# A change to a kernel

A Trainium2 kernel in raw Bass. Each change is traced through the code before it is run; then its result is given, and at the end why.

## The inputs

From the reference program:

~~~python
kernel_name = 'mk_adj_resnorm_d4_adj_r2_b1f5b5'
~~~

The reference program's inputs, by name, type and shape:

~~~text
x: float32 [128, 128, 128]
adj: float32 [128, 128, 128]
nodemask: float32 [128, 128]
L0_gnn_W: float32 [128, 128]
L0_gnn_bias: float32 [128]
L0_gnn_prelu_a: float32 []
L1_gnn_weight: float32 [128, 128]
L1_gnn_bias: float32 [128]
L2_gnn_weight: float32 [5, 128, 128]
L2_gnn_w_ih: float32 [384, 128]
L2_gnn_w_hh: float32 [384, 128]
L2_gnn_b_ih: float32 [384]
L2_gnn_b_hh: float32 [384]
L3_gnn_W1: float32 [5, 128, 256]
L3_gnn_b1: float32 [5, 256]
L3_gnn_W2: float32 [5, 256, 128]
L3_gnn_b2: float32 [5, 128]
L3_gnn_fusion_w: float32 [5]
~~~

## The kernel

This version passes the check below. Parts that the changes do not touch are left out, as marked.

~~~python
from contextlib import ExitStack
import concourse.bass as bass
from concourse import mybir
ALU = mybir.AluOpType
ACT = mybir.ActivationFunctionType
F32 = mybir.dt.float32
BF16 = mybir.dt.bfloat16
F16 = mybir.dt.float16
AX_X = mybir.AxisListType.X
P = 128
EPS = 1e-5
RUNS = [[(0, 25)], [(0, 9)], [(0, 1), (9, 6)], [(6, 3), (12, 3)], [(3, 3), (9, 3)]]
# ... lines 13 to 19 left out
def graph_stack_kernel(nc, x, adj, nodemask, w0, bias0, prelu_a, w1, bias1, gw, w_ih, w_hh,
                       b_ih, b_hh, l3_w1, l3_b1, l3_w2, l3_b2, fusion_w, out):
    B, N, D = x.shape
    L = gw.shape[0]
    G4 = 4
    STEPS_A = B // G4
# ... lines 26 to 31 left out
    ALONE, PIECES = 8, 5
# ... lines 33 to 35 left out
    GC = 16
# ... lines 37 to 52 left out
    with ctx:
        def sem(name):
            return ctx.enter_context(nc.semaphore(name))
        def sb(name, shape, dt=F32, scope=ctx):
            return scope.enter_context(nc.sbuf_tensor(name, shape, dt))
        x2 = sb("x2", [P, B * D])
# ... lines 59 to 61 left out
        alpha = sb("alpha", [P, 1])
# ... lines 63 to 73 left out
        minus = sb("minus", [P, GC])
# ... lines 75 to 83 left out
        psum = ctx.enter_context(nc.psum_tensor("psum", [P, 8 * 512], F32))
        bank = [psum[:, i * 512:(i + 1) * 512] for i in range(8)]
# ... lines 86 to 90 left out
        def part(shape, dt=F32):
# ... lines 92 to 125 left out
        X3 = [sb(f"x3q{i}", [P, QUADS * D]) for i in range(2)]
# ... lines 127 to 133 left out
        prep = pieces(shared, prep0)
        sc_raw = prep((2 * 3 + L) * P)
        wT = prep((3 + L) * P)
        mask_sb = prep(P)
        bias_in = [prep(D) for i in range(2)]
        bias_rest = [prep(D // 2).bitcast(BF16) for i in range(2)]
        prep = pieces(X3[0])
        ones_row = prep(P, rows=1)
        small = prep(P, rows=SMALL)
        w_max, w_min, w_abs = prep(2 * 3 + L), prep(2 * 3 + L), prep(2 * 3 + L)
# ... lines 144 to 150 stand in the diff
        cmp_a = v2[:, 0:sum(SQ)]
# ... lines 152 to 158 stand in the diff
        X1 = [tile(G4 * D) for i in range(4)]
        YT1 = tile(G4 * N)
        WS1 = [tile(G4 * D) for i in range(2)]
        bias_kn = [tile(G4 * D // 2).bitcast(BF16)[0:BIAS_K, :] for i in range(2)]
# ... lines 163 to 165 left out
        MV0, MV1 = [tile(G4 * 2) for i in range(2)], [tile(G4 * 2) for i in range(2)]
        NM1 = [tile(G4) for i in range(2)]
        VE0, VE1 = tile(G4), tile(G4)
        RS0, RS1 = [tile(G4) for i in range(2)], [tile(G4) for i in range(2)]
        assert QUADS * D == G4 * D and N == D
        YB = [sb(f"yb{s}", [P, G4 * D]) for s in range(STREAMS)]
# ... lines 172 to 184 left out
        w_bias = sem("w_bias")
# ... lines 186 to 201 left out
        l3_ld = sem("l3_ld")
        a_ld = [sem(f"a_ld{i}") for i in range(4)]
        a_tadj = sem("a_tadj")
# ... lines 205 to 211 stand in the diff
        a_nmn, a_nm1 = sem("a_nmn"), sem("a_nm1")
        a_x1, a_x2 = sem("a_x1"), sem("a_x2")
        b_lda = [sem(f"b_lda{p}") for p in range(2)]
        b_tr = [sem(f"b_tr{p}") for p in range(2)]
        b_a16, b_sxh, b_sxl, b_h0 = sem("b_a16"), sem("b_sxh"), sem("b_sxl"), sem("b_h0")
# ... lines 217 to 261 left out
        def gth(x):
            l, s, it = x
            return it * STREAMS + (s + 1)
# ... lines 265 to 276 left out
        def halves(t):
            w = G4 * D
            return t[:, 0:w], t[:, w:2 * w]
        def of_group(t, x):
# ... lines 281 to 287 stand in the diff
                first = TURN + 4 + k * REST
                for j in range(first, min(first + REST, TURN + LAST_LAG)):
                    slot(lambda lag: item(j - lag, ROUNDS - 1), (ROUNDS - 1) * TURN + j)
            for k in range(STEPS_C + 2):
# ... lines 292 to 294 left out
                else:
                    step(k, has, rest)
# ... lines 297 to 304 left out
        def by_group(lo, g):
            second = 0 < g < NG - 1
            c = GC * (OFFS[g] - NODES) if second else GC * NODES if g else 0
            return bank[lo + second][:, c:c + GC * SIZES[g]]
# ... lines 309 to 312 left out
        def cols(t, i):
            return t[:, i * P:(i + 1) * P]
# ... lines 315 to 317 left out
        def _(sp):
            def load_a(k):
                if k >= 4:
                    sp.wait_ge(a_xu, k - 3)
                m = k % 4
                sp.dma_start(v4(ADJ[m][:, :]), adj_nm[:, k * G4:(k + 1) * G4, :]).then_inc(a_ld[m], 16)
                sp.dma_start(v4(X0[m][:, :]), x_nm[:, k * G4:(k + 1) * G4, :]).then_inc(a_ld[m], 16)
            load_a(0)
            for i, b in enumerate((bias0, bias1)):
                sp.dma_start(bias_in[i][0:BIAS_K, :], b.partition_broadcast(BIAS_K)).then_inc(w_ld_bias, 16)
            sp.dma_start(alpha[:, :], prelu_a.partition_broadcast(P)).then_inc(w_ld_bias, 16)
# ... lines 329 to 335 left out
            load_a(1)
# ... lines 337 to 341 left out
            load_a(2)
            sp.dma_start(w1_sb[:, :], w1).then_inc(w_ld_w1, 16)
            sp.dma_start(fw[:, :], fusion_w.partition_broadcast(P)).then_inc(w_ld_fw, 16)
            load_a(3)
# ... lines 346 to 355 stand in the diff
                load_a(k)
            n2v = n2[:, :].rearrange("p (q c) -> p q c", c=2 * SLOTS)
# ... lines 358 to 372 left out
            def load_blocks(t):
                if t == AN_AT:
                    sp.wait_ge(l3_v, L3_AN)
# ... lines 376 to 392 left out
            def load_v(i):
                g = i // 2
                if i == 0:
                    sp.wait_ge(l3_v, L3_AN)
# ... lines 397 to 408 left out
            def store_rest(it):
                x = (L - 1, STREAMS - 1, it)
                sp.wait_ge(b_x3, gth(x))
                sp.wait_ge(b_x3h, gth(x))
                g0, g1 = it * STREAMS * G4, (it + 1) * STREAMS * G4
                for lo, hi in ((ROWS_LO, N), (NODES, ROWS_LO)):
                    sp.dma_start(out_nm[lo:hi, g0:g1, :],
                                 x2[lo:hi, g0 * D:g1 * D].rearrange("p (g d) -> p g d", d=D)).then_inc(b_out, 16)
            def slot_b(at, t):
                x = at(-1)
                if x and x[0] == 0 and x[1] < 2:
                    sp.wait_ge(b_a16, gth(x))
                    load_b(x[1] + 2, x[2])
                x = at(0)
                if x:
                    l, s, it = x
                    p = s % 2
                    if l == 2 and s < 2 and not (isinstance(it, int) and it == ROUNDS - 1):
                        sp.wait_ge(b_a16, gth(x) + 2)
                        load_b(s, it + 1)
                    if l == 0 and nth(x) > 2:
                        sp.wait_ge(b_sxl, gth(x))
# ... lines 431 to 447 left out
                if x and x[0] == L - 1:
                    l, s, it = x
                    p = s % 2
                    sp.wait_ge(b_fl, gth(x))
# ... lines 452 to 479 left out
        def _(pool):
# ... lines 481 to 486 left out
            nc.gpsimd.memset(minus[:, :], -1.0).then_inc(w_consts, 1)
# ... lines 488 to 494 left out
            def rstd(mv, ve, rs, n, s_mv, at, s_ve, s_rs):
                pool.wait_ge(s_mv, at)
                nc.gpsimd.tensor_tensor(ve[:, :], mv.rearrange("p (s t) -> p s t", t=2)[:, :, 1],
# ... lines 498 to 539 stand in the diff
                    if i == 0:
                        pool.wait_ge(l3_v, L3_DEG)
                    c0, c1 = i * 4, min(i * 4 + 4, SLOTS)
                    nc.gpsimd.tensor_tensor(dinv[:, c0:c1], deg[:, c0:c1], half[:, 0:c1 - c0], ALU.pow)\
                      .then_inc(l3_pow, 1)
            def zeros(t):
                w = B * SLOTS // ZERO_PARTS
                if 0 <= t - ZERO_M2 < ZERO_POOL:
                    part = t - ZERO_M2
                    if part == 0:
                        pool.wait_ge(a_x1, STEPS_A)
                    nc.gpsimd.memset(m2[:, part * w:(part + 1) * w], 0.0).then_inc(m2_zero, 1)
                if 0 <= t - ZERO_N2 < ZERO_POOL:
                    part = t - ZERO_N2
                    if part == 0:
                        pool.wait_ge(a_x2, STEPS_A)
                    nc.gpsimd.memset(n2[:, part * w:(part + 1) * w], 0.0).then_inc(n2_zero, 1)
            def slot_b(at, t):
                x = at(0)
                if x and x[0] > 0:
                    l, s, it = x
                    pool.wait_ge(b_hth, late(x))
                    nc.gpsimd.tensor_tensor(HT_LO[s % 2], HT[s][:, :], HT_HI[s % 2], ALU.subtract).then_inc(b_htl, 1)
                x = at(16)
                if x and x[0] == L - 1:
                    l, s, it = x
                    wait_apart(pool, b_ym, gth(x))
                    nc.gpsimd.tensor_tensor(YB[s][:, :], YB[s][:, :], of_group(x2, x), ALU.add).then_inc(b_y, 1)
                x = at(4)
                if x and x[0] == L - 1:
                    l, s, it = x
                    hi, lo = halves(FTP[s % 2])
                    pool.wait_ge(b_fh, gth(x))
                    nc.gpsimd.tensor_tensor(lo, HT[s][:, :], hi, ALU.subtract).then_inc(b_fl, 1)
                x = at(13)
                if x and x[0] == L - 1:
                    l, s, it = x
                    wait_apart(pool, b_ye, gth(x))
                    nc.gpsimd.tensor_tensor(v4(YB[s][:, :]), v4(YB[s][:, :]),
                                            maskT[:, bass.ds(it * (STREAMS * G4) + s * G4, G4)].unsqueeze(2)
                                            .to_broadcast([P, G4, D]), ALU.mult).then_inc(b_ym, 1)
                x = at(1)
                if x and x[0] == 0:
# ... lines 583 to 585 left out
                    nc.gpsimd.tensor_tensor(HT[s][:, :], HT_HI[s % 2], HT_LO[s % 2], ALU.add).then_inc(b_h0, 1)
                x = at(7)
                if x and x[0] == L - 1:
# ... lines 589 to 593 left out
                    nc.gpsimd.tensor_tensor(YB[s][:, :], hi, lo, ALU.add).then_inc(b_ye, 1)
# ... lines 595 to 600 left out
                if x:
# ... lines 602 to 605 left out
                    if l == 0:
                        pool.wait_ge(b_h0, gth(x))
                    nc.gpsimd.tensor_tensor(ZH[s % 2][:, :], ZW[s % 2][:, :], HT[s][:, :], ALU.mult).then_inc(b_zh, 1)
                x = at(19)
                if x and x[0] == L - 1:
                    l, s, it = x
                    pool.wait_ge(w_twice, 4)
                    pool.wait_ge(b_mv, gth(x))
                    nc.gpsimd.tensor_scalar(VEB[s][:, :], MVB[s][:, 1:2 * G4:2], twice_s[:, 0:1], twice_b[:, 0:1],
                                            ALU.mult, ALU.add).then_inc(b_ve, 1)
                    pool.wait_ge(b_ve, gth(x))
                    nc.gpsimd.tensor_tensor(RSB[s][:, :], VEB[s][:, :], half[:, 0:G4], ALU.pow).then_inc(b_rs, 1)
                    pool.wait_ge(b_rs, gth(x))
                    nc.gpsimd.tensor_tensor(NMB[s][:, :], MVB[s][:, 0:2 * G4:2], RSB[s][:, :], ALU.mult)\
                      .then_inc(b_nmn, 1)
                    pool.wait_ge(b_nmn, gth(x))
                    nc.gpsimd.tensor_tensor(NMB[s][:, :], NMB[s][:, :], minus[:, 0:G4], ALU.mult).then_inc(b_nm, 1)
            run_b(slot_b)
            def step_c(k, has, rest):
                if has(2):
                    pool.wait_ge(c_mvq, k - 1)
                    nc.gpsimd.tensor_tensor(VEQ[0:QN, :], MVQ[0:QN, 1:2 * QUADS:2], eps[0:QN, 0:QUADS], ALU.add)\
# ... lines 628 to 630 left out
                      .then_inc(c_rsq, 1)
                rest(k)
            run_c(step_c, slot_b)
# ... lines 634 to 656 stand in the diff
                if has(5):
                    wait_apart(act, a_nm1, k - 4)
                    p = (m - 5) % 2
                    for i in range(G4):
                        last = nc.scalar.activation(x2[:, bass.ds(((k - 5) * G4 + i) * D, D)],
                                                    cols(WS1[p], i), ACT.Identity,
                                                    bias=NM1[p][:, i:i + 1], scale=RS1[p][:, i:i + 1])
                    last.then_inc(a_x2, 1)
            def first_x():
                act.wait_ge(a_x2, 2)
                for s in range(2):
                    nc.scalar.activation(halves(X_OF[s])[0], of_group(x2, (0, s, 0)), ACT.Copy, scale=UP_H)\
                      .then_inc(b_sxh, 1)
            def message_weights(some):
                for l in some:
                    act.wait_ge(w_prod, l + 1)
                    nc.scalar.activation(wx_hi[:, l * GATE:(l + 1) * GATE], bank[5 + l % 3][:, 0:GATE], ACT.Copy)\
                      .then_inc(w_hi, 1)
            def weights(k):
                if k == 1:
                    act.wait_ge(w_tr, 1)
                    nc.scalar.activation(maskT[:, :], bank[5][:, 0:P], ACT.Copy, scale=1.0 / UP_H).then_inc(w_ev, 1)
                    nc.scalar.activation(smallT[:, :], bank[5][:, 2 * P:2 * P + SMALL], ACT.Copy).then_inc(w_ev, 1)
# ... lines 680 to 682 left out
                if k == 3:
                    act.wait_ge(w_tr, 2)
                    nc.scalar.activation(wT[:, 0:3 * P], bank[6][:, 0:3 * P], ACT.Copy).then_inc(w_ev, 1)
                    nc.scalar.activation(wT[:, 7 * P:8 * P], bank[6][:, 3 * P:4 * P], ACT.Copy).then_inc(w_ev, 1)
                    nc.scalar.activation(wT[:, 3 * P:7 * P], bank[5][:, :], ACT.Copy).then_inc(w_ev, 1)
                    nc.scalar.activation(wh_hi[:, :], bank[7][:, 0:3 * P], ACT.Copy).then_inc(w_hi, 1)
# ... lines 689 to 696 left out
            def apply_x2(g, some):
                p = g % 2
                wait_apart(act, a_nm1, g + 1)
                for i in some:
                    last = nc.scalar.activation(x2[:, (g * G4 + i) * D:(g * G4 + i + 1) * D], cols(WS1[p], i),
                                                ACT.Identity, bias=NM1[p][:, i:i + 1], scale=RS1[p][:, i:i + 1])
                if G4 - 1 in some:
                    last.then_inc(a_x2, 1)
            apply_x2(ALONE - 5, range(G4))
            def piece_a(part, k, m, has):
# ... lines 707 to 718 stand in the diff
                    nc.scalar.activation(ADJT[m][:, :], a_bank(3, k)[:, :], ACT.Copy).then_inc(a_adjT, 1)
                if part == 4 and has(0):
                    act.wait_ge(a_y0, k + 1)
                    nc.scalar.activation(YT0[:, :], a_bank(4, k)[:, :], ACT.Copy).then_inc(a_yT0, 1)
# ... lines 723 to 737 left out
            def slot_b(at, t):
                x = at(2)
                if x:
# ... lines 741 to 744 left out
                    nc.scalar.activation(PT_HI[s % 2][:, :], P_B, ACT.Copy, scale=UP_P / UP_H).then_inc(b_ph, 1)
# ... lines 746 to 754 left out
                if x and x[0] > 0:
# ... lines 756 to 760 left out
                    if l == 1 and s < 2:
                        act.wait_ge(b_h0, gth(x) + 2)
                    nc.scalar.activation(HT_HI[s % 2], HT[s][:, :], ACT.Copy).then_inc(b_hth, 1)
                x = at(4)
                if x and x[0] == L - 1:
                    l, s, it = x
                    if gth(x) == GROUPS - 1:
# ... lines 768 to 776 left out
                if x:
# ... lines 778 to 780 left out
                    nc.scalar.activation(RT[s % 2][:, :], R_B, ACT.Sigmoid,
                                         bias=brz[:, 0:1], scale=unscale[:, 0:1]).then_inc(b_r, 1)
                if a and a[0] in (2, 3) and a[3](4):
                    apply_x2(a[1] - 4, (0, 1) if a[0] == 2 else (2, 3))
# ... lines 785 to 796 stand in the diff
                if x and x[0] == L - 1:
                    l, s, it = x
                    wait_apart(act, b_nm, gth(x))
                    for i in range(G4 // 2):
                        last = nc.scalar.activation(
                            x2[:, bass.ds(it * (STREAMS * G4 * D) + (s * G4 + i) * D, D)], cols(YB[s], i),
                            ACT.Identity, bias=NMB[s][:, i:i + 1], scale=RSB[s][:, i:i + 1])
                    last.then_inc(b_x3h, 1)
                x = at(2)
                if x:
# ... lines 807 to 809 left out
                    nc.scalar.activation(ZW[s % 2][:, :], Z_B, ACT.Sigmoid,
                                         bias=brz[:, 1:2], scale=unscale[:, 1:2]).then_inc(b_z, 1)
# ... lines 812 to 814 left out
            def step_c(k, has, rest):
# ... lines 816 to 832 left out
                if has(1):
# ... lines 834 to 836 left out
                    for g in range(NG):
                        c = OFFS[g] - NODES
                        nc.scalar.activation(oa[:, :, :, c:c + SIZES[g]] if g else ov, slots2(2, g), ACT.Relu,
                                             bias=nwb2[:, g:g + 1], scale=nw[:, g:g + 1]).then_inc(c_ro, 1)
# ... lines 841 to 847 left out
        def _(dve):
# ... lines 849 to 857 left out
            def apply(dst, tile, mv, rs, n, s_rs, at, s_out):
                dve.wait_ge(s_rs, at)
                for i in range(n):
                    last = nc.vector.tensor_scalar(dst(i), tile[:, i * D:(i + 1) * D], mv[:, 2 * i:2 * i + 1],
                                                   rs[:, i:i + 1], ALU.subtract, ALU.mult)
                last.then_inc(s_out, 1)
# ... lines 864 to 899 left out
            def bias_parts(i):
                r0, r1, r2 = 0, BIAS_ROWS, 2 * BIAS_ROWS
                b, rest, kn = bias_in[i], bias_rest[i], bias_kn[i]
                def four(t, lo, hi):
                    return t[lo:hi, 0:D].unsqueeze(1).to_broadcast([hi - lo, G4, D])
                nc.vector.tensor_copy(v4(kn[r0:r1, :]), four(b, r0, r1)).then_inc(w_bias, 1)
                nc.vector.tensor_copy(rest[0:BIAS_K, :], b[0:BIAS_K, :]).then_inc(w_bias, 1)
                dve.wait_ge(w_bias, 7 * i + 2)
                nc.vector.tensor_tensor(b[0:BIAS_K, :], b[0:BIAS_K, :], rest[0:BIAS_K, :], ALU.subtract)\
                  .then_inc(w_bias, 1)
                dve.wait_ge(w_bias, 7 * i + 3)
                nc.vector.tensor_copy(v4(kn[r1:r2, :]), four(b, r1, r2)).then_inc(w_bias, 1)
                nc.vector.tensor_copy(rest[r2:BIAS_K, :], b[r2:BIAS_K, :]).then_inc(w_bias, 1)
                dve.wait_ge(w_bias, 7 * i + 5)
                nc.vector.tensor_tensor(v4(kn[r2:BIAS_K, :]), four(b, r2, BIAS_K), four(rest, r2, BIAS_K),
# ... lines 915 to 921 stand in the diff
                ins.then_inc(w_v, 1)
                dve.wait_ge(w_v, count[0])
# ... lines 924 to 928 left out
            def gate_biases():
                dve.wait_ge(w_ev, 2)
                link(nc.vector.tensor_tensor(brz[:, :], bih[:, 0:2], bhh[:, 0:2], ALU.add))
# ... lines 932 to 938 left out
            def message_weights(some):
                for l in some:
                    dve.wait_ge(w_hi, l + 2)
                    sl = slice(l * GATE, (l + 1) * GATE)
                    nc.vector.tensor_tensor(wx_lo[:, sl], bank[5 + l % 3][:, 0:GATE], wx_hi[:, sl],
                                            ALU.subtract).then_inc(w_lo, 1)
# ... lines 945 to 953 left out
            def normalised(i):
# ... lines 955 to 977 left out
                if i == 3:
# ... lines 979 to 981 left out
                    nc.vector.tensor_tensor(deg[:, :], deg[:, :], deg0[:, :], ALU.add).then_inc(l3_v, 1)
                    dve.wait_ge(l3_v, L3_DEG)
                    nc.vector.tensor_scalar(deg0[:, :], deg0[:, :], -1.0, 1.0, ALU.mult, ALU.add).then_inc(l3_v, 1)
                if i == L3_AGAIN:
                    dve.wait_ge(l3_v, 7)
                    dve.wait_ge(l3_pow, L3_POWS)
# ... lines 988 to 997 left out
                if i == L3_AGAIN + 4:
                    dve.wait_ge(l3_v, 11)
                    for g in range(NG):
                        d = dinv[:, OFFS[g]:OFFS[g] + SIZES[g]]
# ... lines 1002 to 1024 stand in the diff
                    p = (m - 3) % 2
                    norm(WS1[p], ST1, MV1[p], G4, a_w1, k - 2, a_bs1, a_mv1)
            def first_x():
                for s in range(2):
                    hi, lo = halves(X_OF[s])
                    dve.wait_ge(b_sxh, s + 1)
                    nc.vector.scalar_tensor_tensor(lo, of_group(x2, (0, s, 0)), UP_H, hi, ALU.mult, ALU.subtract)\
                      .then_inc(b_sxl, 1)
            def first_adjacency():
                for s in range(2):
                    dve.wait_ge(b_lda[s], 16)
                    nc.vector.tensor_scalar(A16[s][:, :], ADJR[s][:, :], 0.0, None, ALU.not_equal).then_inc(b_a16, 1)
            def weights(k):
# ... lines 1038 to 1046 left out
                if k == 4:
                    dve.wait_ge(w_hi, 1)
                    nc.vector.tensor_tensor(wh_lo[:, :], bank[7][:, 0:3 * P], wh_hi[:, :],
                                            ALU.subtract).then_inc(w_lo, 1)
                    message_weights((0, 1))
                if k == 5:
# ... lines 1053 to 1061 stand in the diff
                    p = m % 2
                    norm(WS1[p], ST1, MV1[p], G4, a_w1, k - 3, a_bs1, a_mv1)
# ... lines 1064 to 1089 stand in the diff
                    l, s, it = x
                    wait_apart(dve, b_y, gth(x))
                    for i in range(G4):
                        last = nc.vector.bn_stats(STB[s][:, 6 * i:6 * i + 6], cols(YB[s], i))
                    last.then_inc(b_bs, 1)
                x = at(22)
                if x and x[0] == L - 1:
                    l, s, it = x
                    wait_apart(dve, b_rs, gth(x))
                    for i in range(G4 // 2, G4):
                        last = nc.vector.tensor_scalar(
                            x2[:, bass.ds(it * (STREAMS * G4 * D) + (s * G4 + i) * D, D)], cols(YB[s], i),
                            MVB[s][:, 2 * i:2 * i + 1], RSB[s][:, i:i + 1], ALU.subtract, ALU.mult)
# ... lines 1103 to 1111 left out
                if x:
                    l, s, it = x
                    dve.wait_ge(b_z, nth(x))
                    dve.wait_ge(b_n, nth(x))
                    nc.vector.scalar_tensor_tensor(C_B, ZW[s % 2][:, :], 1.0, C_B, ALU.subtract, ALU.mult)\
                      .then_inc(b_q, 1)
# ... lines 1118 to 1124 stand in the diff
                    l, s, it = x
                    dve.wait_ge(b_r, nth(x))
                    dve.wait_ge(b_hn, nth(x))
                    nc.vector.scalar_tensor_tensor(RT[s % 2][:, :], N_B, bhn[:, 0:1], RT[s % 2][:, :],
                                                   ALU.add, ALU.mult).then_inc(b_t1, 1)
                x = at(4)
                if x:
# ... lines 1132 to 1134 left out
                    nc.vector.scalar_tensor_tensor(HT[s][:, :], C_B, UP_H, ZH[s % 2][:, :],
                                                   ALU.mult, ALU.add).then_inc(b_h, 1)
                x = at(3)
                if x:
# ... lines 1139 to 1141 left out
                    nc.vector.tensor_tensor(RT[s % 2][:, :], I_B, RT[s % 2][:, :], ALU.add).then_inc(b_t2, 1)
                x = at(18)
                if x and x[0] == L - 1:
                    l, s, it = x
                    wait_apart(dve, b_bs, gth(x))
# ... lines 1147 to 1150 left out
                if x:
                    l, s, it = x
                    dve.wait_ge(b_ph, nth(x))
                    nc.vector.scalar_tensor_tensor(PT_LO[s % 2][:, :], P_B, UP_P / UP_H, PT_HI[s % 2][:, :],
                                                   ALU.mult, ALU.subtract).then_inc(b_pl, 1)
                for lag, some in ((-10, (0, 1)), (0, (2, 3))):
                    x = at(lag)
                    if x and x[0] == 0 and x[1] in some and (x[1] >= 2 or x[2] > 0):
                        l, s, it = x
                        hi, lo = halves(X_OF[s])
                        dve.wait_ge(b_sxh, gth(x))
# ... lines 1162 to 1172 left out
            def step_c(k, has, rest):
                if has(2):
# ... lines 1175 to 1177 left out
                    for done, (n0, cnt, at) in enumerate(ADDS):
                        if done == ADDS_FREE:
                            dve.wait_ge(c_add, (k - 2) * len(ADDS) + done)
                        nc.vector.tensor_tensor(ov[:, :, n0:n0 + cnt], ov[:, :, n0:n0 + cnt],
                                                oa[:, :, at:at + cnt], ALU.add).then_inc(c_add, 1)
# ... lines 1183 to 1220 left out
        def _(pe):
# ... lines 1222 to 1230 left out
            def weights(k):
                if k == 0:
                    pe.wait_ge(w_bias, 6)
                    pe.wait_ge(w_ld_w0, 16)
                if k == 1:
# ... lines 1236 to 1240 left out
                    nc.tensor.transpose(bank[6][0:1, 0:P], w_top[:, :], ident[:, :]).then_inc(w_topp, 1)
                if k == 2:
                    pe.wait_ge(w_bias, 13)
                    pe.wait_ge(w_ld_w1, 16)
                    pe.wait_ge(w_sc, W_TOP + 1)
                    mm(bank[6][:, 0:1], ones_row[:, :], top_all[:, :], start=True, stop=True).then_inc(w_topp, 1)
                if k == 3:
                    pe.wait_ge(w_sc, W_SCALED)
                    pe.wait_ge(w_ev, 2)
                    for g in range(3):
                        nc.tensor.transpose(bank[6][:, g * P:(g + 1) * P], cols(sc_raw, g), ident[:, :])
                        nc.tensor.transpose(bank[7][:, g * P:(g + 1) * P], cols(sc_raw, 3 + g), ident[:, :])
                    for l in range(L):
                        dst = bank[5][:, l * P:(l + 1) * P] if l < 4 else bank[6][:, 3 * P:4 * P]
                        last = nc.tensor.transpose(dst, cols(sc_raw, 6 + l), ident[:, :])
# ... lines 1256 to 1263 left out
            def four(dst, lhs, rhs, signal, bias=None):
                if bias is not None:
                    mm(dst[:, :], ones_k, bias, start=True, stop=False)
                for i in range(G4):
                    last = mm(cols(dst, i), lhs(i), rhs(i), start=bias is None, stop=bias is None or i == G4 - 1)
                last.then_inc(signal, 1)
            def step_a(k, m, has):
# ... lines 1271 to 1277 stand in the diff
                    if has(1):
                        pe.wait_ge(a_adjT, k)
                    for i in range(G4):
                        last = nc.tensor.transpose(cols(bank[0], i), cols(ADJ[m], i), ident[:, :])
                    last.then_inc(a_tadj, 1)
                if has(3):
                    mp = (m - 3) % 4
                    pe.wait_ge(a_x1, k - 2)
                    four(bank[3], lambda i: cols(X1[mp], i), lambda i: cols(ADJT[mp], i), a_y1)
                if has(0):
                    pe.wait_ge(a_adjT, k + 1)
                    four(bank[1], lambda i: cols(X0[m], i), lambda i: cols(ADJT[m], i), a_y0)
                if has(3):
                    pe.wait_ge(a_yT1, k - 2)
                    if has(4):
                        pe.wait_ge(a_w1, k - 3)
                    four(bank[4], lambda i: cols(YT1, i), lambda i: w1_sb[:, :], a_z1, bias_kn[1])
            pe.wait_ge(w_ident, 2)
            pe.wait_ge(w_consts, 5)
            run_a(pe, step_a, weights)
            def piece_a(part, k, m, has):
                dst = a_bank(part, k)
# ... lines 1300 to 1328 stand in the diff
                pe.wait_ge(c_ldx[k % 4], 16 * G4 * (k // 4 + 1))
                w4 = G4 * SLOTS
                for q in range(QUADS):
                    c = q % 2 * w4
                    last = mm(bank[2 + q // 2][:, c:c + w4], X3Q[k % 4][0:QN, q * D:(q + 1) * D],
# ... lines 1334 to 1340 left out
            def slot_b(at, t):
                x = at(2)
                if x:
                    l, s, it = x
# ... lines 1345 to 1351 stand in the diff
                        pe.wait_ge(b_hth, late(x))
                    reach(pe, b_r, n - 1)
                    hi_passes(R_B, wh_hi, wh_lo, 0, HT_HI[p], True)
# ... lines 1355 to 1357 left out
                    if l == 0:
                        pe.wait_ge(b_a16, gth(x))
                        pe.wait_ge(b_sxl, gth(x))
# ... lines 1361 to 1363 left out
                    for h, half in enumerate(halves(X_OF[s] if l == 0 else HNP[p])):
                        for i in range(G4):
                            last = mm(cols(P_B, i), cols(half, i), cols(A16[s], i), start=h == 0 and i == 0,
# ... lines 1367 to 1396 left out
            def step_c(k, has):
# ... lines 1398 to 1425 left out
                if has(1):
                    pe.wait_ge(c_tn, k)
                    for i in range(PAIRS):
                        c = i % (PAIRS // 2) * W2
                        last = mm(bank[2 + i // (PAIRS // 2)][:, c:c + W2], TN[0:W2, i * P:(i + 1) * P],
# ... lines 1431 to 1451 left out
ADDS = [(0, 9, 0), (9, 6, 10), (0, 1, 9), (6, 3, 16), (12, 3, 19), (3, 3, 22), (9, 3, 25)]
ADDS_FREE = 2
# ... lines 1454 to 1460 stand in the diff
ZERO_PARTS, ZERO_POOL = 8, 4
ZERO_M2, ZERO_N2 = 128, 140
# ... lines 1463 to 1487 left out
~~~

## The check

Each version is built for the chip and then run in the instruction-level simulator with its race detector on. The run must end, and the outputs must be finite and agree with the reference within bounds. A version can fail by a data race, a semaphore race, a deadlock, NaN or inf, wrong values, a read of memory that it has not written, or a refusal by the build. The simulator fills memory that was never written with NaN and refuses most reads of bytes that still belong to an earlier tile.

## Change 1, to the kernel above

~~~diff
--- before.py
+++ after.py
@@ -144,7 +144,7 @@
         w_top, top_all, top_bc = prep(1), prep(1, rows=1), prep(1)
         bound, scale_x, scale_h = prep(3), prep(3), prep(3)
         fw, fmx, fsum = prep(NG), prep(1), prep(1)
-        nalpha = prep(1)
+        rest = prep(1)
         prep = pieces(v1)
         adj25 = prep(NODES * NODES)
         deg, deg0, dinv = prep(SLOTS), prep(SLOTS), prep(SLOTS)
@@ -152,7 +152,7 @@
         tile = pieces(m2)
         ADJ = [tile(G4 * N) for i in range(4)]
         X0 = [tile(G4 * D) for i in range(4)]
-        YT0, UP, UN = tile(G4 * N), tile(G4 * D), tile(G4 * D)
+        YT0 = tile(G4 * N)
         WS0 = [tile(G4 * D) for i in range(2)]
         tile = pieces(n2)
         ADJT = [tile(G4 * N) for i in range(4)]
@@ -205,7 +205,7 @@
         a_adjT = sem("a_adjT")
         a_y0, a_yT0, a_z0 = sem("a_y0"), sem("a_yT0"), sem("a_z0")
         a_y1, a_yT1, a_z1 = sem("a_y1"), sem("a_yT1"), sem("a_z1")
-        a_up, a_un, a_xu, a_w0 = sem("a_up"), sem("a_un"), sem("a_xu"), sem("a_w0")
+        a_up, a_xu, a_w0 = sem("a_up"), sem("a_xu"), sem("a_w0")
         a_w1 = sem("a_w1")
         a_bs0, a_mv0, a_ve0, a_rs0 = sem("a_bs0"), sem("a_mv0"), sem("a_ve0"), sem("a_rs0")
         a_bs1, a_mv1, a_ve1, a_rs1 = sem("a_bs1"), sem("a_mv1"), sem("a_ve1"), sem("a_rs1")
@@ -281,7 +281,7 @@
             l, s, it = x
             return t[:, bass.ds(it * (STREAMS * G4 * D) + s * G4 * D, G4 * D)]
         def a_bank(part, k):
-            return bank[4 + ((k - ALONE) * PIECES + part) % 2]
+            return bank[5] if part == 1 else bank[7] if part == 0 and k == ALONE else bank[4]
         N_B, I_B, P_B, R_B, Z_B, C_B = bank[0], bank[1], bank[2], bank[3], bank[6], bank[7]
         def run_c(step, slot=None):
             def rest(k):
@@ -346,10 +346,12 @@
             def load_b(s, it):
                 q = it * STREAMS + s
                 sp.dma_start(v4(ADJR[s % 2][:, :]), adj_nm[:, bass.ds(q * G4, G4), :]).then_inc(b_lda[s % 2], 16)
-            for k in range(4, ALONE):
+            for k in range(4, ALONE - 2):
                 load_a(k)
             for s in range(2):
                 load_b(s, 0)
+            for k in range(ALONE - 2, ALONE):
+                load_a(k)
             sp.dma_start(adj25[:, :].rearrange("s (i j) -> s i j", i=NODES),
                          adj[:, 0:NODES, 0:NODES]).then_inc(w_ld_a25, 16)
             for k in range(ALONE, ALONE + 2):
@@ -498,42 +500,39 @@
                                         eps[:, 0:n], ALU.add).then_inc(s_ve, 1)
                 pool.wait_ge(s_ve, at)
                 nc.gpsimd.tensor_tensor(rs, ve[:, :], half[:, 0:n], ALU.pow).then_inc(s_rs, 1)
+            def second_scale(k, p):
+                rstd(MV1[p][:, :], VE1, RS1[p][:, :], G4, a_mv1, k - 3, a_ve1, a_rs1)
+                nc.gpsimd.tensor_tensor(NM1[p][:, :], MV1[p][:, 0:2 * G4:2], minus[:, 0:G4], ALU.mult)\
+                  .then_inc(a_nmn, 1)
+                pool.wait_ge(a_rs1, k - 3)
+                pool.wait_ge(a_nmn, k - 3)
+                nc.gpsimd.tensor_tensor(NM1[p][:, :], NM1[p][:, :], RS1[p][:, :], ALU.mult)\
+                  .then_inc(a_nm1, 1)
+            def first_scale(k, p):
+                rstd(MV0[p][:, :], VE0, RS0[p][:, :], G4, a_mv0, k - 1, a_ve0, a_rs0)
+            def apply_x1(k, m, p):
+                pool.wait_ge(a_rs0, k - 1)
+                for i in range(G4):
+                    last = nc.gpsimd.tensor_scalar(cols(X1[(m - 2) % 4], i), cols(WS0[p], i),
+                                                   MV0[p][:, 2 * i:2 * i + 1], RS0[p][:, i:i + 1],
+                                                   ALU.subtract, ALU.mult)
+                last.then_inc(a_x1, 1)
             def step_a(k, m, has):
                 p = m % 2
-                if has(1):
-                    pool.wait_ge(a_up, k)
-                    if has(3):
-                        pool.wait_ge(a_x1, k - 2)
-                    nc.gpsimd.tensor_tensor(WS0[(m - 1) % 2][:, :], UP[:, :], X0[(m - 1) % 4][:, :], ALU.add)\
-                      .then_inc(a_xu, 1)
                 if has(2):
-                    rstd(MV0[p][:, :], VE0, RS0[p][:, :], G4, a_mv0, k - 1, a_ve0, a_rs0)
+                    first_scale(k, p)
+                    apply_x1(k, m, p)
                 if has(4):
-                    rstd(MV1[p][:, :], VE1, RS1[p][:, :], G4, a_mv1, k - 3, a_ve1, a_rs1)
-                    nc.gpsimd.tensor_tensor(NM1[p][:, :], MV1[p][:, 0:2 * G4:2], minus[:, 0:G4], ALU.mult)\
-                      .then_inc(a_nmn, 1)
-                    pool.wait_ge(a_rs1, k - 3)
-                    pool.wait_ge(a_nmn, k - 3)
-                    nc.gpsimd.tensor_tensor(NM1[p][:, :], NM1[p][:, :], RS1[p][:, :], ALU.mult)\
-                      .then_inc(a_nm1, 1)
+                    second_scale(k, p)
             run_a(pool, step_a, lambda k: None)
             def piece_a(part, k, m, has):
                 p = m % 2
                 if part == 0 and has(4):
-                    rstd(MV1[p][:, :], VE1, RS1[p][:, :], G4, a_mv1, k - 3, a_ve1, a_rs1)
-                    nc.gpsimd.tensor_tensor(NM1[p][:, :], MV1[p][:, 0:2 * G4:2], minus[:, 0:G4], ALU.mult)\
-                      .then_inc(a_nmn, 1)
-                    pool.wait_ge(a_rs1, k - 3)
-                    pool.wait_ge(a_nmn, k - 3)
-                    nc.gpsimd.tensor_tensor(NM1[p][:, :], NM1[p][:, :], RS1[p][:, :], ALU.mult)\
-                      .then_inc(a_nm1, 1)
+                    second_scale(k, p)
                 if part == 1 and has(2):
-                    rstd(MV0[p][:, :], VE0, RS0[p][:, :], G4, a_mv0, k - 1, a_ve0, a_rs0)
-                if part == 2 and has(1):
-                    pool.wait_ge(a_up, k)
-                    pool.wait_ge(a_x1, k - 2)
-                    nc.gpsimd.tensor_tensor(WS0[(m - 1) % 2][:, :], UP[:, :], X0[(m - 1) % 4][:, :], ALU.add)\
-                      .then_inc(a_xu, 1)
+                    first_scale(k, p)
+                if part == 2 and has(2):
+                    apply_x1(k, m, p)
             def degrees(t):
                 i = t // PIECES * 2 + t % PIECES - 3 - 2 * POW_AT
                 if t % PIECES >= 3 and 0 <= i < L3_POWS:
@@ -634,23 +633,17 @@
         @block.scalar
         def _(act):
             def step_a(k, m, has):
-                if has(1):
-                    act.wait_ge(a_z0, k)
-                    if has(2):
-                        act.wait_ge(a_xu, k - 1)
-                    nc.scalar.activation(UP[:, :], bank[2][:, :], ACT.Relu).then_inc(a_up, 1)
                 if has(0):
                     act.wait_ge(a_tadj, k + 1)
                     if has(4):
                         act.wait_ge(a_y1, k - 3)
                     nc.scalar.activation(ADJT[m][:, :], bank[0][:, :], ACT.Copy).then_inc(a_adjT, 1)
+                if has(1):
+                    act.wait_ge(a_xu, k)
+                    nc.scalar.activation(bank[2][:, :], bank[2][:, :], ACT.Relu).then_inc(a_up, 1)
                 if has(3):
                     act.wait_ge(a_y1, k - 2)
                     nc.scalar.activation(YT1[:, :], bank[3][:, :], ACT.Copy).then_inc(a_yT1, 1)
-                if has(1):
-                    if has(2):
-                        act.wait_ge(a_w0, k - 1)
-                    nc.scalar.activation(UN[:, :], bank[2][:, :], ACT.Relu, scale=-1.0).then_inc(a_un, 1)
                 if has(0):
                     act.wait_ge(a_y0, k + 1)
                     nc.scalar.activation(YT0[:, :], bank[1][:, :], ACT.Copy).then_inc(a_yT0, 1)
@@ -707,12 +700,9 @@
                 if part == 0 and has(3):
                     act.wait_ge(a_y1, k - 2)
                     nc.scalar.activation(YT1[:, :], a_bank(0, k)[:, :], ACT.Copy).then_inc(a_yT1, 1)
-                if part == 1 and has(1):
-                    act.wait_ge(a_z0, k)
-                    act.wait_ge(a_xu, k - 1)
-                    nc.scalar.activation(UP[:, :], a_bank(1, k)[:, :], ACT.Relu).then_inc(a_up, 1)
-                    act.wait_ge(a_w0, k - 1)
-                    nc.scalar.activation(UN[:, :], a_bank(1, k)[:, :], ACT.Relu, scale=-1.0).then_inc(a_un, 1)
+                if part == 2 and has(1):
+                    act.wait_ge(a_xu, k)
+                    nc.scalar.activation(a_bank(1, k)[:, :], a_bank(1, k)[:, :], ACT.Relu).then_inc(a_up, 1)
                 if part == 3 and has(0):
                     act.wait_ge(a_tadj, k + 1)
                     act.wait_ge(a_y1, k - 3)
@@ -785,12 +775,14 @@
                 x = at(-12)
                 if x and x[0] == 0 and x[1] < 2 and x[2] > 0:
                     l, s, it = x
+                    act.wait_ge(a_x2, gth(x))
                     reach(act, b_at, nth(x) - TURN)
                     reach(act, b_ye, gth(x) - 6)
                     nc.scalar.activation(halves(X_OF[s])[0], of_group(x2, x), ACT.Copy, scale=UP_H).then_inc(b_sxh, 1)
                 x = at(-1)
                 if x and x[0] == 0 and x[1] >= 2:
                     l, s, it = x
+                    act.wait_ge(a_x2, gth(x))
                     reach(act, b_at, nth(x) - STREAMS)
                     nc.scalar.activation(halves(X_OF[s])[0], of_group(x2, x), ACT.Copy, scale=UP_H).then_inc(b_sxh, 1)
                 x = at(21)
@@ -915,7 +907,7 @@
                                         ALU.subtract).then_inc(w_bias, 1)
             dve.wait_ge(w_ld_bias, 16 * 3)
             bias_parts(0)
-            nc.vector.tensor_scalar(nalpha[:, :], alpha[:, :], -1.0, None, ALU.mult).then_inc(w_bias, 1)
+            nc.vector.tensor_scalar(rest[:, :], alpha[:, :], -1.0, 1.0, ALU.mult, ALU.add).then_inc(w_bias, 1)
             count = [0]
             def link(ins):
                 count[0] += 1
@@ -1002,23 +994,30 @@
                         last = nc.vector.tensor_tensor(an[g], an[g],
                                                        d.unsqueeze(2).to_broadcast([P, SIZES[g], SIZES[g]]), ALU.mult)
                     last.then_inc(l3_v, 1)
+            def sloped(k, m, z):
+                dve.wait_ge(a_z0, k)
+                if k >= 3:
+                    dve.wait_ge(a_x1, k - 2)
+                nc.vector.scalar_tensor_tensor(WS0[(m - 1) % 2][:, :], z[:, :], alpha[:, 0:1],
+                                               X0[(m - 1) % 4][:, :], ALU.mult, ALU.add).then_inc(a_xu, 1)
+            def bent(k, m, u):
+                dve.wait_ge(a_up, k)
+                dve.wait_ge(w_bias, 7)
+                nc.vector.scalar_tensor_tensor(WS0[(m - 1) % 2][:, :], u[:, :], rest[:, 0:1],
+                                               WS0[(m - 1) % 2][:, :], ALU.mult, ALU.add).then_inc(a_w0, 1)
+            def second_sum(k, m, z):
+                p = (m - 3) % 2
+                dve.wait_ge(a_z1, k - 2)
+                if k >= 5:
+                    dve.wait_ge(a_x2, k - 4)
+                nc.vector.tensor_tensor(WS1[p][:, :], z[:, :], X1[(m - 3) % 4][:, :], ALU.add).then_inc(a_w1, 1)
             def step_a(k, m, has):
                 if has(1):
-                    dve.wait_ge(a_un, k)
-                    dve.wait_ge(a_xu, k)
-                    nc.vector.scalar_tensor_tensor(WS0[(m - 1) % 2][:, :], UN[:, :], nalpha[:, 0:1],
-                                                   WS0[(m - 1) % 2][:, :], ALU.mult, ALU.add).then_inc(a_w0, 1)
-                if has(2):
-                    p = m % 2
-                    apply(lambda i: cols(X1[(m - 2) % 4], i), WS0[p], MV0[p], RS0[p], G4, a_rs0, k - 1, a_x1)
+                    sloped(k, m, bank[2])
                 if has(3):
-                    p = (m - 3) % 2
-                    dve.wait_ge(a_z1, k - 2)
-                    if has(5):
-                        dve.wait_ge(a_x2, k - 4)
-                    nc.vector.tensor_tensor(WS1[p][:, :], bank[4][:, :], X1[(m - 3) % 4][:, :], ALU.add)\
-                      .then_inc(a_w1, 1)
+                    second_sum(k, m, bank[4])
                 if has(1):
+                    bent(k, m, bank[2])
                     p = (m - 1) % 2
                     norm(WS0[p], ST0, MV0[p], G4, a_w0, k, a_bs0, a_mv0)
                 if has(3):
@@ -1053,9 +1052,8 @@
                     message_weights((2, 3))
                 if k == 6:
                     message_weights((4,))
+                    first_adjacency()
                     first_x()
-                if k == 7:
-                    first_adjacency()
             run_a(dve, step_a, weights)
             def piece_a(part, k, m, has):
                 if part == 0 and has(4) and k > ALONE:
@@ -1064,26 +1062,12 @@
                 if part == 1 and has(2) and k > ALONE:
                     p = m % 2
                     norm(WS0[p], ST0, MV0[p], G4, a_w0, k - 1, a_bs0, a_mv0)
+                if part == 2 and has(1):
+                    sloped(k, m, a_bank(1, k))
                 if part == 3 and has(3):
-                    p = (m - 3) % 2
-                    dve.wait_ge(a_z1, k - 2)
-                    dve.wait_ge(a_x2, k - 4)
-                    nc.vector.tensor_tensor(WS1[p][:, :], a_bank(2, k)[:, :], X1[(m - 3) % 4][:, :], ALU.add)\
-                      .then_inc(a_w1, 1)
-                if part >= 3 and has(2):
-                    p = m % 2
-                    dve.wait_ge(a_rs0, k - 1)
-                    for i in (0, 1) if part == 3 else (2, 3):
-                        last = nc.vector.tensor_scalar(cols(X1[(m - 2) % 4], i), cols(WS0[p], i),
-                                                       MV0[p][:, 2 * i:2 * i + 1], RS0[p][:, i:i + 1],
-                                                       ALU.subtract, ALU.mult)
-                    if part == 4:
-                        last.then_inc(a_x1, 1)
+                    second_sum(k, m, a_bank(2, k))
                 if part == 4 and has(1):
-                    dve.wait_ge(a_un, k)
-                    dve.wait_ge(a_xu, k)
-                    nc.vector.scalar_tensor_tensor(WS0[(m - 1) % 2][:, :], UN[:, :], nalpha[:, 0:1],
-                                                   WS0[(m - 1) % 2][:, :], ALU.mult, ALU.add).then_inc(a_w0, 1)
+                    bent(k, m, a_bank(1, k))
             def slot_b(at, t):
                 x = at(18)
                 if x and x[0] == L - 1:
@@ -1118,7 +1102,7 @@
                 a = piece_of(t)
                 if a:
                     piece_a(*a)
-                if t % PIECES == 2 and t >= L3_FROM:
+                if t % PIECES == L3_FROM % PIECES and t >= L3_FROM:
                     normalised(t // PIECES - L3_FROM // PIECES)
                 x = at(3)
                 if x:
@@ -1271,7 +1255,7 @@
                 if has(1):
                     pe.wait_ge(a_yT0, k)
                     if has(2):
-                        pe.wait_ge(a_un, k - 1)
+                        pe.wait_ge(a_w0, k - 1)
                     four(bank[2], lambda i: cols(YT0, i), lambda i: w0_sb[:, :], a_z0, bias_kn[0])
                 if has(0):
                     pe.wait_ge(a_ld[m], (k - m) * 8 + 32)
@@ -1300,29 +1284,30 @@
                 if part == 0 and has(3):
                     mp = (m - 3) % 4
                     pe.wait_ge(a_x1, k - 2)
-                    if k == ALONE:
+                    if has(1):
+                        pe.wait_ge(a_yT0, k)
+                    else:
                         pe.wait_ge(a_w1, k - 3)
-                    if not has(1):
-                        pe.wait_ge(a_un, STEPS_A)
-                        pe.wait_ge(a_w1, k - 4)
                     four(dst, lambda i: cols(X1[mp], i), lambda i: cols(ADJT[mp], i), a_y1)
                 if part == 1 and has(1):
                     pe.wait_ge(a_yT0, k)
+                    pe.wait_ge(a_w0, k - 1)
                     if k == ALONE:
                         pe.wait_ge(w_lo, L)
                     four(dst, lambda i: cols(YT0, i), lambda i: w0_sb[:, :], a_z0, bias_kn[0])
                 if part == 2 and has(3):
                     pe.wait_ge(a_yT1, k - 2)
+                    if k == ALONE:
+                        pe.wait_ge(a_w1, k - 3)
                     four(dst, lambda i: cols(YT1, i), lambda i: w1_sb[:, :], a_z1, bias_kn[1])
                 if part == 3 and has(0):
                     pe.wait_ge(a_ld[m], k // 4 * 32 + 32)
-                    pe.wait_ge(a_un, k)
+                    pe.wait_ge(a_w1, k - 2)
                     for i in range(G4):
                         last = nc.tensor.transpose(cols(dst, i), cols(ADJ[m], i), ident[:, :])
                     last.then_inc(a_tadj, 1)
                 if part == 4 and has(0):
                     pe.wait_ge(a_adjT, k + 1)
-                    pe.wait_ge(a_w1, k - 2)
                     four(dst, lambda i: cols(X0[m], i), lambda i: cols(ADJT[m], i), a_y0)
             W2 = 2 * SLOTS
             def support(k):
@@ -1345,7 +1330,7 @@
                     p, n = s % 2, nth(x)
                     if n == 1:
                         pe.wait_ge(w_lo, L + 1)
-                        pe.wait_ge(a_un, ALONE - 1)
+                        pe.wait_ge(a_w0, ALONE - 1)
                     if l == 0:
                         pe.wait_ge(b_tr[p], turned(x))
                     else:
@@ -1454,7 +1439,7 @@
 TT_ON_ACT, TT_ON_DVE = (0, 4), (1, 2, 3)
 SHARED = 12288
 BIAS_ROWS, BIAS_K = 32, 96
-L3_FROM, L3_DEG, L3_AN, L3_POWS = 22, 6, 12, 14
+L3_FROM, L3_DEG, L3_AN, L3_POWS = 23, 6, 12, 14
 POW_AT = 8
 L3_AGAIN = 12
 AN_AT = 106
~~~

### Trace

1. Diff, in order.
- `nalpha` becomes `rest` (one column of `X3[0]`).
- `UP`, `UN` leave `m2`; `WS0` moves down.
- Semaphore `a_un` goes.
- `a_bank`: part 1 uses bank 5, part 0 at k=8 bank 7, the rest bank 4.
- SP issues `load_b` before `load_a(6)`, `load_a(7)`.
- Pool drops the X0 add and gains `apply_x1`.
- ACT applies Relu in place in PSUM.
- ACT gains `a_x2` waits in `slot_b`.
- DVE gains `sloped`, `bent`, `second_sum`; `first_adjacency` moves to k=6.
- `normalised` moves to t%5==3, with `L3_FROM` 23.
- PE waits change from `a_un` to `a_w0`, with new bank waits.

2. Arithmetic. `sloped` gives alpha*z + X0, ACT makes relu(z), and `bent` adds (1-alpha)*relu(z). For z>0 the sum is z+X0; for z<0 it is alpha*z+X0. That is PReLU plus the residual.

3. Names. Is `rest` captured by something else? `run_c` defines its own local `def rest(k)`, `step_c` takes a parameter, and `bias_parts` assigns a local. The DVE line reads the outer tensor. It is written as the seventh `w_bias` increment, and `bent` waits `w_bias, 7`. `alpha` is loaded before `w_ld_bias, 16 * 3`, which DVE waits for ahead of everything.

4. Legality. `sloped` and `bent` each have one PSUM tensor input, one SBUF tensor and a pointer scalar; the PSUM page of the Trainium skill allows VectorE one PSUM tensor input. ACT writes fp32 into PSUM, which is legal. Pool `apply_x1` touches only SBUF (`WS0`, `MV0`, `RS0`, `X1`).

5. One bank-2 trip, k=1. PE raises `a_z0` to 1; DVE `sloped` reads and raises `a_xu`; ACT waits `a_xu, 1`, rewrites bank 2 and raises `a_up`; DVE `bent` waits `a_up, 1` and raises `a_w0`. PE at k=2 waits `a_w0, 1`. The three engines alternate, so no collision. `bent` reading `WS0` after `sloped` is covered through `a_xu` to `a_up`. The next group begins with a start=True bias matmul, so old contents do not accumulate.

6. Buffer reuse once `apply_x1` is on Pool. `WS0` at k=5 holds item 4; its last holder was item 2, whose `a_x1` is 3 = k-2, which `sloped` waits for. The norm rewriting `MV0` follows the same wait. `X1[(m-2)%4]` at k=7 (item 5) held item 1; `second_sum` read it as `a_w1`=2. Pool waits `a_mv0, 6`, issued by DVE at step 6 after `second_sum` had raised `a_w1` to 4. `second_sum` reads Pool's `X1` through `a_x1` → PE y1 → `a_yT1` → `a_z1`. The X0 load at k=4 waits `a_xu, 1`, now `sloped`'s read; PE's y0 of that item precedes z0. Closed.

7. Is there a cycle in `step_a`? DVE at k waits `a_x1, k-2`, raised by Pool at step k-1 from `a_mv0, k-2`, raised by DVE at step k-2. Pool at k waits `a_mv0, k-1` and `a_mv1, k-3`, both from DVE step k-1. ACT issues adjT before the Relu, and PE reaches the transpose after z0, needing `a_w0, k-1` and `a_yT0, k`, besides the load and `a_adjT, k`. No cycle.

8. Banks in pieces. At k=8, part 0 writes bank 7. Bank 7 held the l=2 message weights (5+2%3), read by ACT and DVE in `message_weights((2, 3))`, just ahead of weights k==6. PE waits `a_x1, 6`, which rests on `a_mv0, 6` from DVE step 6, after those reads. ACT reads bank 7 into `YT1`; the printed later uses of `C_B` follow its tanh stage. The line first filling `C_B` is left out, but PE waits `a_yT1, 6` at part 2.

9. Bank 4. At k=8 part 2 waits `a_w1, 5`, the read of step 7's z1. Part 3 waits `a_w1, k-2`, the read of part 2. Part 4 waits `a_adjT, k+1`. Next part 0 (k=9) waits `a_yT0, 9`, the read of part 4. At the tail, k=STEPS_A+1, the bank's last user is z1 of count k-3, matched by `a_w1, k-3`; at k=STEPS_A `has(1)` holds and `a_yT0, k` covers the last y0.

10. Bank 5. At k=8 part 1 waits `w_lo, L`, so no message weight remains there, and `a_w0, 7`. From k=9 `a_w0, k-1` comes from `bent` at part 4 of k-1. ACT's Relu at part 2 and DVE's `sloped` at part 2 are ordered by `a_xu`. `P_B` (bank 2) is first written after `a_w0, 7`, which follows all three accesses.

11. Pieces across engines. `apply_x1` at part 2 of k=8 gives `a_x1`=7; PE part 0 at k=9 wants 7, and `sloped` at part 2 of k=9 wants 7. `second_sum` at k=8 wants `a_x2` 4; `apply_x2(ALONE - 5)` supplies group 3, count 4. PE part 3 waits on DVE part 3, which waits on PE part 2: no loop.

12. The self-wait `act.wait_ge(a_x2, gth(x))`: can it stand ahead of its own increment? Taking four streams and a turn of 20 slots, group 4it+s is finished at slot 20it+5s-17. For lag -12 the need is 20it+s-12: s=0 gives -17 before -12, s=1 gives -12 before -11. For lag -1, s=3 gives -2 before 2. Groups 0 to 3 are done before the slots. The wait is met.

13. `L3_FROM`: t=23 gives index 23//5 - 23//5 = 0, t%5==3. Degrees end at index 3, t=38; Pool powers start at t=43. Index 16 falls at t=103, ahead of `AN_AT` 106, and SP waits anyway.

14. SP order. `load_b` now follows `a_xu`≥2 instead of 4. What `ADJR` aliases is left out; the printed lines show no conflict. `first_adjacency` at k=6 waits `b_lda[s], 16`, which nothing on DVE's later path gates, and it follows `message_weights((4,))`, after which the weight scratch has been consumed.

15. Zeroing `m2` on Pool waits `a_x1, STEPS_A`, now Pool's own last read of `WS0`; `X0` reads precede it. The other zeroing parts are left out.

16. Forecast: no fault follows from the printed lines. The riskiest new access is y1 into bank 7 at k=8, closed by `pe.wait_ge(a_x1, k - 2)` through DVE's order; the unseen placement of `ADJR` is the remaining doubt. The version should pass.

Verdict before the run: it passes the check (chance of passing: 77 in 100).

### Result

The version passed the check. It also gave the right result on a Trainium2 chip.

## Why change 1 passed

A near version failed with a data race:

~~~text
RaceCondition: Single-core race (core 0)
READ(x2) without proper synchronization with prior op WRITE(x2) which is Activation instruction #51, but this READ is only synchronized with Activation instructions through #50.
Prior Instruction I-3142 : ACT Activation wait:S[a_nm1]>=3 out=[dt.float32@x2_set+1024:[[16384, 128], [1, 128]]] in=[dt.float32@n2_set+4608:[[6784, 128], [1, 128]], dt.float32@x3q1_set+80:[[512, 128], [1, 1]], dt.float32@x3q1_set+104:[[512, 128], [1, 1]], 0] func=ActivationFunctionType.Identity 
[cut]
~~~

From that version to this one:

~~~diff
--- before.py
+++ after.py
@@ -776,4 +776,5 @@
                 if x and x[0] == 0 and x[1] < 2 and x[2] > 0:
                     l, s, it = x
+                    act.wait_ge(a_x2, gth(x))
                     reach(act, b_at, nth(x) - TURN)
                     reach(act, b_ye, gth(x) - 6)
@@ -782,4 +783,5 @@
                 if x and x[0] == 0 and x[1] >= 2:
                     l, s, it = x
+                    act.wait_ge(a_x2, gth(x))
                     reach(act, b_at, nth(x) - STREAMS)
                     nc.scalar.activation(halves(X_OF[s])[0], of_group(x2, x), ACT.Copy, scale=UP_H).then_inc(b_sxh, 1)
~~~

The easiest place to break is ACT reading its own `x2`. In `slot_b` it copies `of_group(x2, x)` into `X_OF`, and ACT wrote those columns itself in `step_a` or `apply_x2`. `act.wait_ge(a_x2, gth(x))` keeps this right: the last write of each group raises `a_x2`, so for s=2, it=0 the copy waits for 3.

The near version lacks only those two waits. Its message names an ACT write at `x2_set+1024` waiting `a_nm1` >= 3. That is 8*128 elements, graph 8, the first write of group 2. The cut text hides the reader, likely the lag -1 copy for s=2.

The change also moved an indirect cover. Before, PE's part 0 at k == ALONE waited `a_w1, k-3` = 5. DVE raises that value only after `a_x2, 3`, and ACT's part 0 wait on `a_y1` inherited it. Now `pe.wait_ge(a_w1, k - 3)` stands in part 2, so part 0 likely inherits only `a_x2, 2`. With `a_yT0, k` in part 0, which covers step 7's `YT0` copy just before group 2's first write, this fits "through #50". The slot alignment is left out.

The rule is drawn from the message together with the repair, since the reader's engine is cut and both added waits stand on ACT: queue order alone does not order a read after the same engine's write. The skill's VectorE page reports stale same-engine reads on the chip, including a ScalarE accumulator case. The near version on a chip: not run.

The trace in hindsight. Step 12 met the deciding lines but asked only whether the new wait could hang. Its slots recount correctly (20it+5s-17 against 20it+s-12 and 20it+s-1), on an assumed four streams and turn of 20. It never asked what the wait protects. Step 9 cited `a_w1, 5` at part 2 without noting that it had left part 0, where it also covered ACT. Step 16 named bank 7 as the riskiest access; the near run points at `x2`. Steps 8, 14 and 15 leaned on left-out lines: the filling of `C_B`, what `ADJR` aliases, and the other zeroing parts. The pass settles these for the check's run, and the stated chip run gave the right result.

To carry over. When a change moves or drops a wait on one engine, check which other engines inherited order through it, including an engine that later reads its own writes; there, look for a wait on the semaphore of the write itself.
